# A change to a kernel

A Trainium2 kernel in raw Bass. Each change is traced through the code before it is run; then its result is given, and at the end why.

## The inputs

From the reference program:

~~~python
kernel_name = 'mk_dlrm_tower_d1_rec_r8_26dd7d'
~~~

The reference program's inputs, by name, type and shape:

~~~text
r_dense_features: float32 [512, 128]
ids: int32 [512, 26]
tbl_0: float32 [1250, 128]
tbl_1: float32 [1250, 128]
tbl_2: float32 [12500, 128]
tbl_3: float32 [1000, 128]
tbl_4: float32 [1000, 128]
tbl_5: float32 [1250, 128]
tbl_6: float32 [125000, 128]
tbl_7: float32 [1250, 128]
tbl_8: float32 [1000, 128]
tbl_9: float32 [1250, 128]
tbl_10: float32 [1000, 128]
tbl_11: float32 [1000, 128]
tbl_12: float32 [1250, 128]
tbl_13: float32 [12500, 128]
tbl_14: float32 [1000, 128]
tbl_15: float32 [1250, 128]
tbl_16: float32 [12500, 128]
tbl_17: float32 [1000, 128]
tbl_18: float32 [12500, 128]
tbl_19: float32 [1000, 128]
tbl_20: float32 [1000, 128]
tbl_21: float32 [12500, 128]
tbl_22: float32 [12500, 128]
tbl_23: float32 [12500, 128]
tbl_24: float32 [1000, 128]
tbl_25: float32 [1000, 128]
W_top1: float32 [607, 512]
b_top1: float32 [512]
W_top2: float32 [512, 256]
b_top2: float32 [256]
W_top3: float32 [256, 1]
~~~

## The kernel

This version passes the check below.

~~~python
from contextlib import ExitStack
import numpy as np
import concourse.bass as bass
from concourse import mybir
ALU = mybir.AluOpType
ACT = mybir.ActivationFunctionType
F32 = mybir.dt.float32
F32R = mybir.dt.float32r
BF16 = mybir.dt.bfloat16
I32 = mybir.dt.int32
P = 128
B = 512
D = 128
F = 26
N = F + 1
NPAD = 32
TILES = B // P
BANK = 512
H1, H2 = 512, 256
M1, M2 = H1 // P, H2 // P
ONEHOT_TABLES = [4, 10, 11, 19, 20, 24, 25, 3, 8, 14]
LOOKUP_FROM = [0] * 8 + [P, 2 * P]
V = 1000
CH = 8
CH_V = CH - 1
VP = V // CH
VP_A = VP // 16 * 16
NOH = len(ONEHOT_TABLES)
WHOLE = LOOKUP_FROM.count(0)
TABLE_RING = 4
WORK_RING = 2
ROWS_RING = 3
def is_gathered(f, t):
    return f not in ONEHOT_TABLES or t * P < LOOKUP_FROM[ONEHOT_TABLES.index(f)]
GATHERED = [f for f in range(F) if is_gathered(f, 0)]
SOURCES = [[f + 1 for f in GATHERED if is_gathered(f, t)] for t in range(TILES)]
GROUPS = [(t, s[i:i + 4]) for t, s in enumerate(SOURCES) for i in range(0, len(s), 4)]
AFTER_LOOKUP = [[]] + [[h - 1] for h in range(1, WHOLE)]
BEFORE_QUARTER = [7]
BEFORE_LOOP = [8, 9, 10]
AT_START = [[], [], [17]]
IN_MIDDLE = [[11], [14], []]
AT_END = [[12, 13], [15, 16], []]
ORDER = sum(AFTER_LOOKUP, []) + BEFORE_QUARTER + BEFORE_LOOP
for _t in range(TILES - 1):
    ORDER += AT_START[_t] + IN_MIDDLE[_t] + AT_END[_t]
assert ORDER == list(range(len(GROUPS)))
GROUPS_UP_TO = [sum(t <= tile for t, _ in GROUPS) for tile in range(TILES)]
WARM_UP = 14
HIGH, LOW = PARTS = range(2)
TRI = 3
TRIANGLE = []
_at = 0
for _i in range(0, N, TRI):
    TRIANGLE.append((_i, N - 1 - _i, _at))
    _at += TRI * (N - 1 - _i)
ZC = -(-_at // P)
ZUSED = _at
def runs(features):
    out = []
    for slot, n in enumerate(features):
        if out and out[-1][1] + out[-1][2] == n:
            out[-1][2] += 1
        else:
            out.append([slot, n, 1])
    return out
def weight_rows():
    first_row = [D + sum(N - 1 - a for a in range(i)) for i in range(N)]
    out = []
    for i, length, at in TRIANGLE:
        for u in range(TRI):
            row, z, left = first_row[i + u], at + u * length, N - 1 - (i + u)
            if out and out[-1][0] + out[-1][2] == row and out[-1][1] + out[-1][2] == z:
                out[-1][2] += left
            elif left > 0:
                out.append([row, z, left])
    cut = []
    for row, z, left in out:
        while left:
            k = min(left, P - z % P)
            cut.append((row, z, k))
            row, z, left = row + k, z + k, left - k
    return cut
def build(nc, dense_by_column, ids, ids_by_table, tables, w1, b1, w2, b2, w3, identity, table_rows, out):
    with ExitStack() as ctx:
        def sb(name, shape, dt):
            return ctx.enter_context(nc.sbuf_tensor(name, shape, dt))
        def sem(name):
            return ctx.enter_context(nc.semaphore(name))
        ident_sb = sb("ident_sb", [P, P], F32)
        row_id = sb("row_id", [P, CH], F32)
        minus_row_id = sb("minus_row_id", [P, 1], F32)
        distance = sb("distance", [VP, B], F32)
        ident = ident_sb[:, :]
        nothing = sb("nothing", [P, BANK], BF16)
        ids_sb = sb("ids_sb", [P, TILES, F], I32)
        dense_sb = sb("dense_sb", [D, B], F32)
        rows_sb = sb("rows_sb", [P, ROWS_RING, len(GATHERED), D], F32)
        xt = sb("xt", [P, B, NPAD], F32)
        table_sb = sb("table_sb", [VP, TABLE_RING, CH * D], F32)
        parts_sb = [sb(f"part{i}_sb", [VP, WORK_RING, CH * D], F32R) for i in PARTS]
        idrow = sb("idrow", [P, TABLE_RING, B], I32)
        onehot = sb("onehot", [VP, WORK_RING, CH, B], F32R)
        zz = sb("zz", [P, N + 1, NPAD], F32)
        z = sb("z", [P, ZC * P], F32)
        zt = sb("zt", [P, 2, ZC, P], F32)
        h1 = sb("h1", [P, 2, M1, P], F32)
        h2 = sb("h2", [P, 2, M2, P], F32)
        w1z = sb("w1z", [P, ZC, H1], F32)
        w1d = sb("w1d", [P, 3, H1], F32)
        w2_sb = sb("w2_sb", [P, M1, H2], F32)
        w3_sb = sb("w3_sb", [P, M2], F32)
        b1_sb = sb("b1_sb", [P, M1], F32)
        b2_sb = sb("b2_sb", [P, M2], F32)
        y_sb = sb("y_sb", [1, B], F32)
        def bank(name, banks=1):
            return ctx.enter_context(nc.psum_tensor(name, [P, banks, BANK], F32))
        ps_a = bank("ps_a", 2)
        ps_rows = bank("ps_rows", 2)
        ps_gram = bank("ps_gram", 2)
        ps_z = bank("ps_z")
        ps_h2 = bank("ps_h2")
        SPB = P // 4 // 2
        ids_landed = sem("ids_landed")
        ident_landed = sem("ident_landed")
        row_id_landed = sem("row_id_landed")
        dense_landed = sem("dense_landed")
        w1d_landed = sem("w1d_landed")
        w1z_landed = sem("w1z_landed")
        layers_landed = sem("layers_landed")
        idrow_landed = [sem(f"idrow_landed{i}") for i in range(TABLE_RING)]
        table_landed = [sem(f"table_landed{i}") for i in range(TABLE_RING)]
        group_landed = [sem(f"group_landed{g}") for g in range(len(GROUPS))]
        nothing_zeroed = sem("nothing_zeroed")
        w1z_zeroed = sem("w1z_zeroed")
        pads_zeroed = sem("pads_zeroed")
        w1d_summed = sem("w1d_summed")
        onehot_ready = sem("onehot_ready")
        last_onehot_ready = sem("last_onehot_ready")
        dense_copied = sem("dense_copied")
        row_id_negated = sem("row_id_negated")
        distance_ready = sem("distance_ready")
        part_ready = [sem(f"part{i}_ready") for i in PARTS]
        lookup_done = sem("lookup_done")
        lookup_copied = sem("lookup_copied")
        group_turned = sem("group_turned")
        group_copied = sem("group_copied")
        gram_done = sem("gram_done")
        blocks_turned = sem("blocks_turned")
        triangle_packed = sem("triangle_packed")
        z_turned = sem("z_turned")
        z_copied = sem("z_copied")
        h1_done = sem("h1_done")
        h1_low_ready = sem("h1_low_ready")
        h1_high_ready = sem("h1_high_ready")
        h2_done = sem("h2_done")
        h2_ready = sem("h2_ready")
        y_done = sem("y_done")
        y_copied = sem("y_copied")
        stored = sem("stored")
        def diagonal(i, length):
            flat, step = zz[:, :, :].rearrange("p m n -> p (m n)"), NPAD + 1
            first = i * step + 1
            return flat[:, first:first + TRI * step].rearrange("p (r l) -> p r l", r=TRI)[:, :, 0:length]
        W1Z = weight_rows()
        block = ctx.enter_context(nc.Block())
        @block.sync
        def _(sp):
            def load_table(h):
                s, f = h % TABLE_RING, ONEHOT_TABLES[h]
                if h >= TABLE_RING:
                    sp.wait_ge(lookup_done, h - TABLE_RING + 1)
                sp.dma_start(idrow[:, s, :], ids_by_table[f:f + 1, :].to_broadcast([P, B])).then_inc(idrow_landed[s], 16)
                rows = tables[f].rearrange("(p c) d -> p (c d)", c=CH)
                sp.dma_start(table_sb[0:VP_A, s, :], rows[0:VP_A, :]).then_inc(table_landed[s], 16)
                sp.dma_start(table_sb[VP_A:VP, s, :], rows[VP_A:VP, :]).then_inc(table_landed[s], 16)
            sp.dma_start(ids_sb[:, :, :], ids.rearrange("(t p) f -> p t f", p=P)).then_inc(ids_landed, 16)
            sp.dma_start(row_id[:, :], table_rows).then_inc(row_id_landed, 16)
            load_table(0)
            sp.dma_start(ident_sb[:, :], identity).then_inc(ident_landed, 16)
            sp.dma_start(dense_sb[:, :], dense_by_column).then_inc(dense_landed, 16)
            for h in range(1, TABLE_RING):
                load_table(h)
            sp.wait_ge(w1z_zeroed, 1)
            per_table = -(-len(W1Z) // (NOH - TABLE_RING))
            for h in range(TABLE_RING, NOH):
                load_table(h)
                if h == TABLE_RING:
                    sp.dma_start(w1d[:, 0, :], w1[0:D, :]).then_inc(w1d_landed, 16)
                    sp.dma_start(w1d[:, 1, :], w1[w1.shape[0] - D:, :]).then_inc(w1d_landed, 16)
                first = (h - TABLE_RING) * per_table
                for row, at, count in W1Z[first:first + per_table]:
                    sp.dma_start(w1z[at % P:at % P + count, at // P, :], w1[row:row + count, :]).then_inc(w1z_landed, 16)
            sp.dma_start(w2_sb[:, :, :], w2.rearrange("(m p) n -> p m n", p=P)).then_inc(layers_landed, 16)
            with nc.allow_non_contiguous_dma(reason="biases and the last layer's weights: a value per partition"):
                sp.dma_start(w3_sb[:, :], w3.rearrange("(m p) o -> p (m o)", p=P)).then_inc(layers_landed, 16)
                sp.dma_start(b1_sb[:, :], b1.rearrange("(m p) -> p m", p=P)).then_inc(layers_landed, 16)
                sp.dma_start(b2_sb[:, :], b2.rearrange("(m p) -> p m", p=P)).then_inc(layers_landed, 16)
            sp.wait_ge(y_copied, TILES)
            sp.dma_start(out.rearrange("b o -> o b"), y_sb[:, :]).then_inc(stored, 16)
            sp.wait_ge(stored, 16)
        @block.gpsimd
        def _(pool):
            pool.wait_ge(ids_landed, 16)
            for g, (t, features) in enumerate(GROUPS):
                if t >= ROWS_RING and t != GROUPS[g - 1][0]:
                    pool.wait_ge(group_turned, GROUPS_UP_TO[t - ROWS_RING])
                for n in features:
                    f = n - 1
                    pool.indirect_dma_start(
                        rows_sb[:, t % ROWS_RING, GATHERED.index(f), :], None, tables[f],
                        bass.IndirectOffsetOnAxis(ids_sb[:, t, f:f + 1], 0),
                    ).then_inc(group_landed[g], 16)
        @block.tensor
        def _(pe):
            def lookup(h, parts=PARTS):
                w, lo = h % WORK_RING, LOOKUP_FROM[h]
                if HIGH in parts and h >= 2:
                    pe.wait_ge(lookup_copied, h - 1)
                for part in parts:
                    pe.wait_ge(part_ready[part], h + 1)
                    for c in range(CH):
                        if part == HIGH and c < CH_V:
                            pe.wait_ge(onehot_ready, CH_V * h + c + 1)
                        elif part == HIGH:
                            pe.wait_ge(last_onehot_ready, h + 1)
                        last = pe.matmul(ps_a[:, h % 2, lo:], parts_sb[part][:, w, c * D:(c + 1) * D],
                                         onehot[:, w, c, lo:], start=(part == HIGH and c == 0),
                                         stop=(part == LOW and c == CH - 1))
                if LOW in parts:
                    last.then_inc(lookup_done, 1)
            def turn_group(g):
                t, features = GROUPS[g]
                if g >= 2:
                    pe.wait_ge(group_copied, g - 1)
                if g == 0:
                    pe.wait_ge(ident_landed, 16)
                pe.wait_ge(group_landed[g], 16 * len(features))
                for slot, n in enumerate(features):
                    last = pe.transpose(ps_rows[:, g % 2, slot * P:(slot + 1) * P],
                                        rows_sb[:, t % ROWS_RING, GATHERED.index(n - 1), :], ident)
                last.then_inc(group_turned, 1)
            def gram(t, quarter):
                if quarter == 0:
                    pe.wait_ge(group_copied, GROUPS_UP_TO[t])
                    if t == 0:
                        pe.wait_ge(dense_copied, 1)
                    pe.wait_ge(lookup_copied, sum(lo < (t + 1) * P for lo in LOOKUP_FROM))
                    pe.wait_ge(pads_zeroed, t + 1)
                    if t:
                        pe.wait_ge(blocks_turned, t)
                for b in range(quarter * 8, quarter * 8 + 8):
                    k, s = b // SPB, b % SPB
                    for j in range(4):
                        x = xt[:, t * P + 32 * j + b, :]
                        last = pe.matmul(ps_gram[32 * j:32 * j + 32, k, s * N:(s + 1) * N], x, x[:, 0:N],
                                         start=True, stop=True)
                if quarter == 3:
                    last.then_inc(gram_done, 1)
            def turn_z(t):
                pe.wait_ge(triangle_packed, t + 1 if t < TILES - 1 else t + 2)
                if t:
                    pe.wait_ge(z_copied, t)
                for c in range(ZC):
                    last = pe.transpose(ps_z[:, 0, c * P:(c + 1) * P], z[:, c * P:(c + 1) * P], ident)
                last.then_inc(z_turned, 1)
            def layer1_dense(t):
                if t == 0:
                    pe.wait_ge(w1d_summed, 1)
                    pe.wait_ge(lookup_copied, NOH)
                else:
                    pe.wait_ge(h1_low_ready, t)
                    pe.wait_ge(h1_high_ready, t)
                for m in range(M1):
                    pe.matmul(ps_a[:, m // 2, (m % 2) * P:(m % 2 + 1) * P], w1d[:, 2, m * P:(m + 1) * P],
                              dense_sb[:, t * P:(t + 1) * P], start=(m % 2 == 0), stop=False, skip_group_check=True)
            def layer1_pairs(t, k):
                if k == 0:
                    if t == 0:
                        pe.wait_ge(w1z_landed, 16 * len(W1Z))
                    pe.wait_ge(z_copied, t + 1)
                for m in range(2 * k, 2 * k + 2):
                    for c in range(ZC):
                        last = pe.matmul(ps_a[:, k, (m % 2) * P:(m % 2 + 1) * P], w1z[:, c, m * P:(m + 1) * P],
                                         zt[:, t % 2, c, :], start=False, stop=(c == ZC - 1), skip_group_check=True)
                last.then_inc(h1_done, 1)
            def layer2(t, half):
                if half == 0:
                    pe.wait_ge(layers_landed, 64)
                    if t:
                        pe.wait_ge(y_copied, t)
                pe.wait_ge(h1_high_ready if half else h1_low_ready, t + 1)
                for k in range(half * M1 // 2, (half + 1) * M1 // 2):
                    for m in range(M2):
                        last = pe.matmul(ps_h2[:, 0, m * P:(m + 1) * P], w2_sb[:, k, m * P:(m + 1) * P], h1[:, t % 2, k, :],
                                         start=(k == 0 and m == 0), stop=(k == M1 - 1), skip_group_check=True)
                if half:
                    last.then_inc(h2_done, 1)
            def layer3(t):
                pe.wait_ge(h2_ready, t + 1)
                for k in range(M2):
                    last = pe.matmul(ps_h2[0:1, 0, H2:H2 + P], w3_sb[:, k:k + 1], h2[:, t % 2, k, :],
                                     start=(k == 0), stop=(k == M2 - 1))
                last.then_inc(y_done, 1)
            pe.wait_ge(nothing_zeroed, 1)
            for _ in range(WARM_UP):
                pe.matmul(ps_z[:, 0, :], nothing[:, 0:P], nothing[:, :], start=True, stop=True)
            for h in range(WHOLE):
                lookup(h)
                for g in AFTER_LOOKUP[h]:
                    turn_group(g)
            fill = [(h, part) for h in range(WHOLE, NOH) for part in PARTS]
            for quarter in range(4):
                if quarter == 3:
                    for g in BEFORE_QUARTER:
                        turn_group(g)
                gram(0, quarter)
                if fill:
                    h, part = fill.pop(0)
                    lookup(h, [part])
            assert not fill
            for g in BEFORE_LOOP:
                turn_group(g)
            layer1_dense(0)
            turn_z(0)
            for t in range(TILES - 1):
                for g in AT_START[t]:
                    turn_group(g)
                gram(t + 1, 0)
                layer1_pairs(t, 0)
                gram(t + 1, 1)
                for g in IN_MIDDLE[t]:
                    turn_group(g)
                layer1_pairs(t, 1)
                gram(t + 1, 2)
                layer2(t, 0)
                if t < TILES - 2:
                    layer2(t, 1)
                    gram(t + 1, 3)
                else:
                    gram(t + 1, 3)
                    layer2(t, 1)
                if t < TILES - 2:
                    layer3(t)
                for g in AT_END[t]:
                    turn_group(g)
                layer1_dense(t + 1)
                turn_z(t + 1)
                if t == TILES - 2:
                    layer3(t)
            t = TILES - 1
            layer1_pairs(t, 0)
            layer1_pairs(t, 1)
            layer2(t, 0)
            layer2(t, 1)
            layer3(t)
        BY_VECTOR = [len(TRIANGLE)] * (TILES - 1) + [len(TRIANGLE) - 4]
        @block.vector
        def _(dve):
            def zero_pads(t):
                dve.memset(xt[:, t * P:(t + 1) * P, N:NPAD], 0.0).then_inc(pads_zeroed, 1)
            dve.memset(nothing[:, :], 0.0).then_inc(nothing_zeroed, 1)
            dve.memset(w1z[:, :, :], 0.0).then_inc(w1z_zeroed, 1)
            zero_pads(0)
            dve.wait_ge(row_id_landed, 16)
            def prepare_lookup(h):
                s, w = h % TABLE_RING, h % WORK_RING
                dve.wait_ge(idrow_landed[s], 16 * (h // TABLE_RING + 1))
                if h >= WORK_RING:
                    dve.wait_ge(lookup_done, h - WORK_RING + 1)
                for c in range(CH_V):
                    dve.tensor_scalar(onehot[:, w, c, LOOKUP_FROM[h]:], idrow[0:VP, s, LOOKUP_FROM[h]:],
                                      row_id[0:VP, c:c + 1], None, ALU.is_equal).then_inc(onehot_ready, 1)
                dve.wait_ge(part_ready[HIGH], h + 1)
                dve.tensor_tensor(parts_sb[LOW][:, w, :], table_sb[:, s, :], parts_sb[HIGH][:, w, :].bitcast(F32),
                                  ALU.subtract).then_inc(part_ready[LOW], 1)
            for h in range(NOH):
                prepare_lookup(h)
            dve.memset(z[:, ZUSED:], 0.0)
            dve.wait_ge(w1d_landed, 32)
            dve.tensor_tensor(w1d[:, 2, :], w1d[:, 0, :], w1d[:, 1, :], ALU.add).then_inc(w1d_summed, 1)
            for t in range(1, TILES):
                zero_pads(t)
            for t in range(TILES):
                dve.wait_ge(gram_done, t + 1)
                if t:
                    dve.wait_ge(triangle_packed, t)
                dve.transpose(zz[:, 0:N, :], ps_gram[:, :, 0:SPB * N].rearrange("p k (s m) -> p m k s", m=N)) \
                   .then_inc(blocks_turned, 1)
                dve.wait_ge(blocks_turned, t + 1)
                if t:
                    dve.wait_ge(z_turned, t)
                for i, length, at in TRIANGLE[:BY_VECTOR[t]]:
                    last = dve.tensor_copy(
                        z[:, at:at + TRI * length].rearrange("p (r l) -> p r l", r=TRI),
                        diagonal(i, length))
                last.then_inc(triangle_packed, 1)
                dve.wait_ge(h1_done, 2 * (t + 1))
                if t == 0:
                    dve.wait_ge(layers_landed, 64)
                if t >= 2:
                    dve.wait_ge(h2_done, t - 1)
                for m in range(M1 // 2, M1):
                    last = dve.tensor_scalar(h1[:, t % 2, m, :], ps_a[:, 1, (m % 2) * P:(m % 2 + 1) * P],
                                             b1_sb[:, m:m + 1], 0.0, ALU.add, ALU.max)
                last.then_inc(h1_high_ready, 1)
        @block.scalar
        def _(act):
            def round_table(h):
                s, w = h % TABLE_RING, h % WORK_RING
                act.wait_ge(table_landed[s], 32 * (h // TABLE_RING + 1))
                if h >= WORK_RING:
                    act.wait_ge(lookup_done, h - WORK_RING + 1)
                act.copy(parts_sb[HIGH][:, w, :], table_sb[:, s, :]).then_inc(part_ready[HIGH], 1)
            def last_onehot(h):
                s, w, lo = h % TABLE_RING, h % WORK_RING, LOOKUP_FROM[h]
                act.wait_ge(idrow_landed[s], 16 * (h // TABLE_RING + 1))
                if h == 0:
                    act.wait_ge(row_id_negated, 1)
                else:
                    act.wait_ge(last_onehot_ready, h)
                act.activation(distance[:, lo:], idrow[0:VP, s, lo:], ACT.Abs, bias=minus_row_id[0:VP, :]) \
                   .then_inc(distance_ready, 1)
                if h >= WORK_RING:
                    act.wait_ge(lookup_done, h - WORK_RING + 1)
                act.wait_ge(distance_ready, h + 1)
                act.activation(onehot[:, w, CH - 1, lo:], distance[:, lo:], ACT.Relu, bias=1.0, scale=-1.0) \
                   .then_inc(last_onehot_ready, 1)
            def copy_lookup(h):
                act.wait_ge(lookup_done, h + 1)
                lo = LOOKUP_FROM[h]
                act.copy(xt[:, lo:, ONEHOT_TABLES[h] + 1], ps_a[:, h % 2, lo:]).then_inc(lookup_copied, 1)
            def copy_group(g):
                t, features = GROUPS[g]
                act.wait_ge(group_turned, g + 1)
                for slot, n, count in runs(features):
                    last = act.copy(
                        xt[:, t * P:(t + 1) * P, n:n + count],
                        ps_rows[:, g % 2, slot * P:(slot + count) * P].rearrange("p (n b) -> p b n", n=count))
                last.then_inc(group_copied, 1)
            def pack_triangle(t):
                act.wait_ge(blocks_turned, t + 1)
                if t:
                    act.wait_ge(z_turned, t)
                for i, length, at in TRIANGLE[BY_VECTOR[t]:]:
                    last = act.copy(z[:, at:at + TRI * length].rearrange("p (r l) -> p r l", r=TRI),
                                    diagonal(i, length))
                last.then_inc(triangle_packed, 1)
            def copy_z(t):
                act.wait_ge(z_turned, t + 1)
                if t >= 2:
                    act.wait_ge(h1_done, 2 * (t - 1))
                act.copy(zt[:, t % 2, :, :], ps_z[:, 0, 0:ZC * P].rearrange("p (c b) -> p c b", c=ZC)).then_inc(z_copied, 1)
            def relu1_low(t):
                act.wait_ge(h1_done, 2 * t + 1)
                if t == 0:
                    act.wait_ge(layers_landed, 64)
                if t >= 2:
                    act.wait_ge(h2_done, t - 1)
                for m in range(M1 // 2):
                    last = act.activation(h1[:, t % 2, m, :], ps_a[:, 0, m * P:(m + 1) * P], ACT.Relu, bias=b1_sb[:, m:m + 1])
                last.then_inc(h1_low_ready, 1)
            def relu2(t):
                act.wait_ge(h2_done, t + 1)
                if t >= 2:
                    act.wait_ge(y_done, t - 1)
                for m in range(M2):
                    last = act.activation(h2[:, t % 2, m, :], ps_h2[:, 0, m * P:(m + 1) * P], ACT.Relu, bias=b2_sb[:, m:m + 1])
                last.then_inc(h2_ready, 1)
            def copy_y(t):
                act.wait_ge(y_done, t + 1)
                act.copy(y_sb[:, t * P:(t + 1) * P], ps_h2[0:1, 0, H2:H2 + P]).then_inc(y_copied, 1)
            act.wait_ge(row_id_landed, 16)
            act.mul(minus_row_id[:, :], row_id[:, CH - 1:CH], -1.0).then_inc(row_id_negated, 1)
            for h in range(WORK_RING):
                last_onehot(h)
                round_table(h)
            act.wait_ge(dense_landed, 16)
            act.copy(xt[:, :, 0], dense_sb[:, :]).then_inc(dense_copied, 1)
            for h in range(NOH):
                copy_lookup(h)
                if h + WORK_RING < NOH:
                    round_table(h + WORK_RING)
                    last_onehot(h + WORK_RING)
                for g in AFTER_LOOKUP[h] if h < WHOLE else []:
                    copy_group(g)
                if h == WHOLE:
                    for g in BEFORE_QUARTER:
                        copy_group(g)
            for g in BEFORE_LOOP:
                copy_group(g)
            copy_z(0)
            for t in range(TILES - 1):
                for g in AT_START[t]:
                    copy_group(g)
                relu1_low(t)
                for g in IN_MIDDLE[t]:
                    copy_group(g)
                relu2(t)
                if t < TILES - 2:
                    copy_y(t)
                for g in AT_END[t]:
                    copy_group(g)
                if BY_VECTOR[t + 1] < len(TRIANGLE):
                    pack_triangle(t + 1)
                copy_z(t + 1)
                if t == TILES - 2:
                    copy_y(t)
            t = TILES - 1
            relu1_low(t)
            relu2(t)
            copy_y(t)
_INPUTS = ["ids"] + [f"tbl_{f}" for f in range(F)] + ["W_top1", "b_top1", "W_top2", "b_top2", "W_top3"]
def kernel(**inputs):
    import concourse.bacc as bacc
    from concourse.bass_utils import run_bass_kernel_spmd
    nc = bacc.Bacc("TRN2", target_bir_lowering=False, num_devices=1)
    arrays = {name: np.ascontiguousarray(inputs[name]) for name in _INPUTS}
    arrays["dense_by_column"] = np.ascontiguousarray(np.asarray(inputs["r_dense_features"]).T)
    arrays["ids_by_table"] = np.ascontiguousarray(np.asarray(inputs["ids"]).T)
    arrays["identity"] = np.eye(P, dtype=np.float32)
    arrays["table_rows"] = np.arange(P * CH, dtype=np.float32).reshape(P, CH)
    a = {name: nc.dram_tensor(name, x.shape, mybir.dt.from_np(x.dtype), kind="ExternalInput").ap()
         for name, x in arrays.items()}
    out = nc.dram_tensor("y", (B, 1), F32, kind="ExternalOutput").ap()
    build(nc, a["dense_by_column"], a["ids"], a["ids_by_table"], [a[f"tbl_{f}"] for f in range(F)],
          a["W_top1"], a["b_top1"], a["W_top2"], a["b_top2"], a["W_top3"], a["identity"], a["table_rows"], out)
    result = run_bass_kernel_spmd(nc, [arrays], core_ids=[0])
    return result.results[0]["y"]
~~~

## The check

Each version is built for the chip and then run in the instruction-level simulator with its race detector on. The run must end, and the outputs must be finite and agree with the reference within bounds. A version can fail by a data race, a semaphore race, a deadlock, NaN or inf, wrong values, a read of memory that it has not written, or a refusal by the build. The simulator fills memory that was never written with NaN and refuses most reads of bytes that still belong to an earlier tile.

## Change 1, to the kernel above

~~~diff
--- before.py
+++ after.py
@@ -147,6 +147,7 @@
         group_copied = sem("group_copied")
         gram_done = sem("gram_done")
         blocks_turned = sem("blocks_turned")
+        first_chunk_packed = sem("first_chunk_packed")
         triangle_packed = sem("triangle_packed")
         z_turned = sem("z_turned")
         z_copied = sem("z_copied")
@@ -162,6 +163,10 @@
             flat, step = zz[:, :, :].rearrange("p m n -> p (m n)"), NPAD + 1
             first = i * step + 1
             return flat[:, first:first + TRI * step].rearrange("p (r l) -> p r l", r=TRI)[:, :, 0:length]
+        def z_bank(t, c):
+            return ps_rows[:, 0, :] if t == TILES - 1 and c == 0 else ps_z[:, 0, :]
+        def h2_block(t, m):
+            return ps_rows[:, 1, 0:P] if t == TILES - 1 and m == M2 - 1 else ps_h2[:, 0, m * P:(m + 1) * P]
         W1Z = weight_rows()
         block = ctx.enter_context(nc.Block())
         @block.sync
@@ -257,12 +262,17 @@
                                          start=True, stop=True)
                 if quarter == 3:
                     last.then_inc(gram_done, 1)
-            def turn_z(t):
-                pe.wait_ge(triangle_packed, t + 1 if t < TILES - 1 else t + 2)
+            def turn_z(t, chunks):
+                if t < TILES - 1:
+                    pe.wait_ge(triangle_packed, t + 1)
+                elif 0 in chunks:
+                    pe.wait_ge(first_chunk_packed, 1)
+                else:
+                    pe.wait_ge(triangle_packed, t + 2)
                 if t:
                     pe.wait_ge(z_copied, t)
-                for c in range(ZC):
-                    last = pe.transpose(ps_z[:, 0, c * P:(c + 1) * P], z[:, c * P:(c + 1) * P], ident)
+                for c in chunks:
+                    last = pe.transpose(z_bank(t, c)[:, c * P:(c + 1) * P], z[:, c * P:(c + 1) * P], ident)
                 last.then_inc(z_turned, 1)
             def layer1_dense(t):
                 if t == 0:
@@ -274,16 +284,17 @@
                 for m in range(M1):
                     pe.matmul(ps_a[:, m // 2, (m % 2) * P:(m % 2 + 1) * P], w1d[:, 2, m * P:(m + 1) * P],
                               dense_sb[:, t * P:(t + 1) * P], start=(m % 2 == 0), stop=False, skip_group_check=True)
-            def layer1_pairs(t, k):
+            def layer1_pairs(t, k, chunks=range(ZC)):
                 if k == 0:
                     if t == 0:
                         pe.wait_ge(w1z_landed, 16 * len(W1Z))
-                    pe.wait_ge(z_copied, t + 1)
+                    pe.wait_ge(z_copied, t + 1 + (t == TILES - 1 and ZC - 1 in chunks))
                 for m in range(2 * k, 2 * k + 2):
-                    for c in range(ZC):
+                    for c in chunks:
                         last = pe.matmul(ps_a[:, k, (m % 2) * P:(m % 2 + 1) * P], w1z[:, c, m * P:(m + 1) * P],
                                          zt[:, t % 2, c, :], start=False, stop=(c == ZC - 1), skip_group_check=True)
-                last.then_inc(h1_done, 1)
+                if ZC - 1 in chunks:
+                    last.then_inc(h1_done, 1)
             def layer2(t, half):
                 if half == 0:
                     pe.wait_ge(layers_landed, 64)
@@ -296,9 +307,21 @@
                                          start=(k == 0 and m == 0), stop=(k == M1 - 1), skip_group_check=True)
                 if half:
                     last.then_inc(h2_done, 1)
+            def layer2_last():
+                t = TILES - 1
+                pe.wait_ge(y_copied, t)
+                for m in range(M2):
+                    for k in range(M1):
+                        if m == 0 and k == 0:
+                            pe.wait_ge(h1_low_ready, t + 1)
+                        if m == 0 and k == M1 // 2:
+                            pe.wait_ge(h1_high_ready, t + 1)
+                        last = pe.matmul(h2_block(t, m), w2_sb[:, k, m * P:(m + 1) * P], h1[:, t % 2, k, :],
+                                         start=(k == 0), stop=(k == M1 - 1))
+                    last.then_inc(h2_done, 1)
             def layer3(t):
-                pe.wait_ge(h2_ready, t + 1)
                 for k in range(M2):
+                    pe.wait_ge(h2_ready, M2 * t + k + 1)
                     last = pe.matmul(ps_h2[0:1, 0, H2:H2 + P], w3_sb[:, k:k + 1], h2[:, t % 2, k, :],
                                      start=(k == 0), stop=(k == M2 - 1))
                 last.then_inc(y_done, 1)
@@ -322,37 +345,44 @@
             for g in BEFORE_LOOP:
                 turn_group(g)
             layer1_dense(0)
-            turn_z(0)
+            turn_z(0, range(ZC))
             for t in range(TILES - 1):
                 for g in AT_START[t]:
                     turn_group(g)
-                gram(t + 1, 0)
-                layer1_pairs(t, 0)
-                gram(t + 1, 1)
-                for g in IN_MIDDLE[t]:
-                    turn_group(g)
-                layer1_pairs(t, 1)
-                gram(t + 1, 2)
-                layer2(t, 0)
                 if t < TILES - 2:
+                    gram(t + 1, 0)
+                    layer1_pairs(t, 0)
+                    gram(t + 1, 1)
+                    for g in IN_MIDDLE[t]:
+                        turn_group(g)
+                    layer1_pairs(t, 1)
+                    gram(t + 1, 2)
+                    layer2(t, 0)
                     layer2(t, 1)
                     gram(t + 1, 3)
+                    layer3(t)
+                    for g in AT_END[t]:
+                        turn_group(g)
+                    layer1_dense(t + 1)
+                    turn_z(t + 1, range(ZC))
                 else:
+                    layer1_pairs(t, 0)
+                    gram(t + 1, 0)
+                    gram(t + 1, 1)
+                    layer1_pairs(t, 1)
+                    gram(t + 1, 2)
                     gram(t + 1, 3)
+                    layer2(t, 0)
                     layer2(t, 1)
-                if t < TILES - 2:
-                    layer3(t)
-                for g in AT_END[t]:
-                    turn_group(g)
-                layer1_dense(t + 1)
-                turn_z(t + 1)
-                if t == TILES - 2:
+                    layer1_dense(t + 1)
+                    turn_z(t + 1, range(1))
+                    turn_z(t + 1, range(1, ZC))
                     layer3(t)
             t = TILES - 1
-            layer1_pairs(t, 0)
-            layer1_pairs(t, 1)
-            layer2(t, 0)
-            layer2(t, 1)
+            for chunks in (range(1), range(1, ZC)):
+                layer1_pairs(t, 0, chunks)
+                layer1_pairs(t, 1, chunks)
+            layer2_last()
             layer3(t)
         BY_VECTOR = [len(TRIANGLE)] * (TILES - 1) + [len(TRIANGLE) - 4]
         @block.vector
@@ -394,6 +424,8 @@
                     last = dve.tensor_copy(
                         z[:, at:at + TRI * length].rearrange("p (r l) -> p r l", r=TRI),
                         diagonal(i, length))
+                    if t == TILES - 1 and at < P <= at + TRI * length:
+                        last.then_inc(first_chunk_packed, 1)
                 last.then_inc(triangle_packed, 1)
                 dve.wait_ge(h1_done, 2 * (t + 1))
                 if t == 0:
@@ -446,11 +478,14 @@
                     last = act.copy(z[:, at:at + TRI * length].rearrange("p (r l) -> p r l", r=TRI),
                                     diagonal(i, length))
                 last.then_inc(triangle_packed, 1)
-            def copy_z(t):
-                act.wait_ge(z_turned, t + 1)
+            def copy_z(t, chunks=range(ZC)):
+                first, count = chunks[0], len(chunks)
+                act.wait_ge(z_turned, t + 1 + (first > 0))
                 if t >= 2:
                     act.wait_ge(h1_done, 2 * (t - 1))
-                act.copy(zt[:, t % 2, :, :], ps_z[:, 0, 0:ZC * P].rearrange("p (c b) -> p c b", c=ZC)).then_inc(z_copied, 1)
+                act.copy(zt[:, t % 2, first:first + count, :],
+                         z_bank(t, first)[:, first * P:(first + count) * P].rearrange("p (c b) -> p c b", c=count)) \
+                   .then_inc(z_copied, 1)
             def relu1_low(t):
                 act.wait_ge(h1_done, 2 * t + 1)
                 if t == 0:
@@ -461,12 +496,12 @@
                     last = act.activation(h1[:, t % 2, m, :], ps_a[:, 0, m * P:(m + 1) * P], ACT.Relu, bias=b1_sb[:, m:m + 1])
                 last.then_inc(h1_low_ready, 1)
             def relu2(t):
-                act.wait_ge(h2_done, t + 1)
                 if t >= 2:
                     act.wait_ge(y_done, t - 1)
                 for m in range(M2):
-                    last = act.activation(h2[:, t % 2, m, :], ps_h2[:, 0, m * P:(m + 1) * P], ACT.Relu, bias=b2_sb[:, m:m + 1])
-                last.then_inc(h2_ready, 1)
+                    act.wait_ge(h2_done, t + 1 + (m if t == TILES - 1 else 0))
+                    act.activation(h2[:, t % 2, m, :], h2_block(t, m), ACT.Relu, bias=b2_sb[:, m:m + 1]) \
+                       .then_inc(h2_ready, 1)
             def copy_y(t):
                 act.wait_ge(y_done, t + 1)
                 act.copy(y_sb[:, t * P:(t + 1) * P], ps_h2[0:1, 0, H2:H2 + P]).then_inc(y_copied, 1)
@@ -503,7 +538,11 @@
                     copy_group(g)
                 if BY_VECTOR[t + 1] < len(TRIANGLE):
                     pack_triangle(t + 1)
-                copy_z(t + 1)
+                if t < TILES - 2:
+                    copy_z(t + 1)
+                else:
+                    copy_z(t + 1, range(1))
+                    copy_z(t + 1, range(1, ZC))
                 if t == TILES - 2:
                     copy_y(t)
             t = TILES - 1
~~~

### Trace

1. The diff in order.
- Adds semaphore `first_chunk_packed`.
- `z_bank(t, c)`: chunk 0 of the last tile goes to `ps_rows` bank 0, all else to `ps_z`. `h2_block(t, m)`: block 1 of the last tile goes to `ps_rows` bank 1, else `ps_h2`.
- `turn_z` takes chunks; waits on `first_chunk_packed` or `triangle_packed`; increments `z_turned` per call.
- `layer1_pairs` takes chunks; `z_copied` wait and `h1_done` increment change.
- `layer2_last` for t=3: m outer, `h2_done` per m.
- `layer3`: `h2_ready` wait moves into the k loop.
- PE order for t=2 is rearranged, and the tail is split by chunk.
- DVE increments `first_chunk_packed`.
- `copy_z` takes chunks; `relu2` waits and increments per m.
- ACT calls `copy_z(3, ...)` twice.

2. Constants. `TRIANGLE` is (0,26,0), (3,23,78), (6,20,147), (9,17,207), (12,14,258), (15,11,300), (18,8,333), (21,5,357), (24,2,372), with total 378, so ZC=3. `BY_VECTOR[3]`=5: DVE writes columns 0..299, ACT 300..377. Groups per tile are 5, 5, 4, 4, so 18 in all. Group 16 uses `ps_rows` bank 0, group 17 bank 1.

3. Does `first_chunk_packed` fire once and late enough? `at < P <= at + TRI * length`: entry 0 has 128<=78, false; entry 1 has 78<128<=147, true; entry 2 has 147<128, false. One increment, on entry 1, after entry 0 on DVE's strict FIFO. Columns 0..127 are then complete. Later DVE writes start at 147 and ACT writes at 300, so the transpose of `z[:, 0:128]` does not overlap them. It closes.

4. `z_turned`: t=0,1,2 give 3, then 4 and 5. `copy_z(3, range(1))` waits 3+1+0=4, and the second call waits 5. DVE and `pack_triangle(3)` wait 3 before rewriting `z`. `triangle_packed`: 3 after t=2, plus DVE's and ACT's at t=3, makes 5; the second `turn_z` waits t+2=5, the total, so both increments are needed. Closed.

5. Is `ps_rows` free? `gram(3, 0)` does `pe.wait_ge(group_copied, GROUPS_UP_TO[t])` with 18, so ACT has read every group before `turn_z(3, ...)` writes bank 0 and before `layer2_last` writes bank 1. While ACT copies chunk 0 out of `ps_rows` bank 0, PE writes `ps_z` columns 128..383, a different bank. `ps_z` itself was last read by `copy_z(2)`, and `pe.wait_ge(z_copied, t)` with 3 covers it.

6. `zt` slot 1. `copy_z(3, ...)` waits `h1_done` >= 4, the end of `layer1_pairs(1, 1)`, the previous reader of the slot. `layer1_pairs(3, 0, range(1))` waits `z_copied` 4 and reads chunk 0; ACT may be writing chunks 1,2, which are disjoint bytes. `layer1_pairs(3, 0, range(1, ZC))` waits 5. Shapes: [128,1,128] and [128,2,128] on both sides. `h1_done` is 6 before the tail; the chunk-0 calls add nothing, then 7 and 8. `relu1_low(3)` waits 7, DVE waits 8. `ps_a` bank 0 is read while PE writes bank 1 only. All pairs matmuls have `start=False` after the `layer1_dense(3)` starts, so accumulation survives the split. Closed.

7. Can the t=2 order hang? PE: group 17, pairs(2,0) needing `z_copied` 3 (ACT at the end of t=1), gram(3,0) needing `group_copied` 18 and `blocks_turned` 3, gram(3,1), pairs(2,1), gram(3,2..3), layer2(2), dense(3), the two turns, layer3(2). ACT: group 17, relu1_low(2) needing `h1_done` 5, relu2(2) needing `h2_done` 3, pack_triangle(3) needing `blocks_turned` 4, copies of z, copy_y(2). DVE at t=2 needs `h1_done` 6, supplied before gram(3,3), then `gram_done` 4. No cycle.

8. The last layer 2. `layer2_last` waits `y_copied` 3, then `h1_low_ready` 4 and `h1_high_ready` 4 before k=2; each m is its own group in its own bank. `h2_done` becomes 4 and 5; `relu2(3)` waits 4+0 and 4+1. ACT reads `ps_h2` for m=0 while PE writes `ps_rows` bank 1. Then layer3(3) k=0 writes `ps_h2` after `h2_ready` 7, when m=0 has been read; ACT's m=1 read is of `ps_rows`. This tile is clean.

9. `relu2` and `layer3` for the other tiles. ACT runs
`act.activation(h2[:, t % 2, m, :], h2_block(t, m), ...).then_inc(h2_ready, 1)` for m=0,1. For t=0 both blocks are `ps_h2[:, 0, 0:128]` and `ps_h2[:, 0, 128:256]`. `h2_ready` becomes 1 after m=0 and 2 after m=1. PE runs `pe.wait_ge(h2_ready, M2 * t + k + 1)`, which is 1 for k=0, then a matmul into `ps_h2[0:1, 0, H2:H2 + P]`, columns 256..383 of the same bank, quadrant 0. Before the change PE waited for the whole of `relu2`. Is the m=1 read ordered before that matmul by anything else?

10. Between `layer2(0, 1)` and `layer3(0)` on PE stands only `gram(1, 3)`; gram's waits are under `if quarter == 0`. So nothing orders ACT's m=1 read of `ps_h2` against layer3's k=0 write. The Trainium skill's PSUM page says a TensorE write and a ScalarE read in one bank × quadrant at once are a `PSUM_COLLISION`, even at disjoint columns, and that guards must be by bank. The same holds at t=1, with `h2_ready` 3 and the m=1 read that posts 4.

11. At t=2, `layer3(2)` follows the second `turn_z(3, ...)`, whose wait for `triangle_packed` 5 needs `pack_triangle(3)`, which ACT issues after `relu2(2)`. That tile is ordered. The exposure is t=0 and t=1.

12. How certain is the overlap in time? `gram(1, 3)` is 32 small matmuls between `h2_done` and layer3, and two 128-column activations may finish within it. The column ranges 128..255 and 256..383 do not meet. A check on actual overlap or on exact bytes could therefore stay quiet; a check of order by bank reports it. The values would be right if the accesses do not coincide.

13. Remaining: `h2_ready` reaches 8 and layer3(3) waits 7, 8. `h2` slot reuse waits `y_done` t-1. `y_copied` reaches 4. No SBUF grows, and the new operands are PSUM read by ACT and written by PE, both legal.

14. Weighing: counts, deadlock, slots and values all close. The one fault is the early `layer3` wait, which leaves a PE write and an ACT read of bank `ps_h2` unordered at t=0 and t=1. The forecast is a data race by PSUM bank conflict, with doubt over whether the detector judges by order or by actual overlap.

Verdict before the run: it fails with a data race (chance of passing: 32 in 100).

### Result

The version failed with a data race.

~~~text
PsumBankConflict: PSUM bank conflict (core 0): PE WRITE(ps_h2) and the earlier Activation READ(ps_h2) both use PSUM bank 7, partitions 0-31, and nothing orders them: the earlier instruction is Activation instruction #68 and engine PE is only synchronized with Activation instructions through #67.
Prior Instruction I-1740 : ACT Activation wait:S[h2_done]>=1 out=[dt.float32@h2_set+128:[[512, 128], [1, 128]]] in=[dt.float32@ps_h2_set+128:[[512, 128], [1, 128]], dt.float32@b2_sb_set+1:[[2, 128], [1, 1]], 1, 0] func=ActivationFunctionType.Relu  update:S[h2_ready]++1
Current Instruction I-976 :  PE Matmult wait:S[h2_ready]>=1 out=[dt.float32@ps_h2_set+256:[[512, 1], [1, 128]]] in=[dt.float32@h2_set:[[512, 128], [1, 128]], dt.float32@w3_sb_set:[[2, 128], [1, 1]]] start_tensor_calc=True stop_tensor_calc=False tile_size=(128, 32) tile_position=(0, 0) 
~~~

## Trying a fix

Steps 9 and 10 found this fault: the message's `h2_ready` >= 1 is `layer3(0)` at k=0, Activation #68 is the m=1 read at `ps_h2` offset 128, and the Matmult writes offset 256 of bank 7. Tiles sharing that bank need both increments first.

~~~diff
--- before.py
+++ after.py
@@ -322,5 +322,5 @@
             def layer3(t):
                 for k in range(M2):
-                    pe.wait_ge(h2_ready, M2 * t + k + 1)
+                    pe.wait_ge(h2_ready, M2 * t + k + 1 if t == TILES - 1 else M2 * (t + 1))
                     last = pe.matmul(ps_h2[0:1, 0, H2:H2 + P], w3_sb[:, k:k + 1], h2[:, t % 2, k, :],
                                      start=(k == 0), stop=(k == M2 - 1))
~~~

Tiles 0, 1 and 2 now wait for `h2_ready` 2, 4 and 6, so both reads of `ps_h2` precede the first write of `layer3`. Tile 3 keeps 7 and 8, its second block being in `ps_rows`. `relu2` needs only `h2_done` and an earlier `y_done`, so no cycle forms. The remaining risk is a second fault in the split last tile, whose counts and banks appear to close. Chance of passing: 91 in 100.

The patched version passed the check.

The run confirms that ordering both `relu2` reads before `layer3` in tiles 0, 1 and 2 satisfies the check; the patched version was not run on a chip. The patch cures the fault. It gives up the early start of `layer3` at tiles 0 and 1, which the shared bank made unsafe. At tile 2 it takes nothing away, since step 11 already orders that tile. The last tile keeps its split waits.

## Why change 1 failed

The deciding rule is order by bank and quadrant, from the Trainium skill's PSUM page; disjoint columns do not help. Before the change, `relu2` posted `h2_ready` once, after its last activation, and `layer3` waited for `t + 1`, so both reads came first. On a chip that page gives `PSUM_COLLISION` with wrong reads if the two accesses coincide. `gram(1, 3)` may delay PE enough, but nothing guarantees it; not run.

The trace in hindsight. The forecast was right. Steps 9 and 10 decided it, and both hold. The result settles the doubt of step 12: the check objects to missing order, whatever the columns or the timing. The passing run of the patched version fits the closures of steps 3 to 8 in the simulator, since those lines are unchanged there. That t=1 would also be reported is likely; the failing run stopped at tile 0. The trace named no second fault, and the run of the patched version showed none.

To carry over. When a wait is split so that a consumer starts after the first of several pieces, check what the consumer writes as well as what it reads: its PSUM output may share a bank and quadrant with a piece that another engine has yet to read, and the answer can differ between the last tile and the others.
